# Interleaved row layout and new DMA split for the query/key stacks, with a new schedule for the early cross-attention max tiles

A Trainium2 kernel in raw Bass, reviewed for correctness before it was run.

## The reference

~~~python
import numpy as np
import jax
import jax.numpy as jnp
def _softmax(x, axis=-1):
    return jax.nn.softmax(x, axis=axis)
def _gelu(x):
    return jax.nn.gelu(x, approximate=True)
def _silu(x):
    return jax.nn.silu(x)
def _sigmoid(x):
    return jax.nn.sigmoid(x)
def _layernorm(x, axis=-1, eps=1e-05):
    m = jnp.mean(x, axis=axis, keepdims=True)
    v = jnp.var(x, axis=axis, keepdims=True)
    return (x - m) / jnp.sqrt(v + eps)
def _scatter_add(tgt, idx, src, axis=0):
    return tgt.at[idx].add(src)
def _segment_sum(src, seg, n):
    return jax.ops.segment_sum(src, seg, n)
kernel_name = 'mk_xattn_seq_d1_seqx_r4_994c63'
def setup_inputs(seed: int=0):
    np.random.seed(seed)
    _w = jnp.asarray
    def _rec_inputs():
        import jax
        import jax.numpy as jnp
        _rk = jax.random.key(seed)
        x = -0.0002928 + 1 * jax.random.normal(jax.random.fold_in(_rk, 1), (4, 1024, 256), jnp.float32)
        _lenS = 1024 - jax.random.randint(jax.random.fold_in(_rk, 7), (4,), 0, max(1, 1024 // 4) + 1, jnp.int32)
        _lenS2 = 154 - jax.random.randint(jax.random.fold_in(_rk, 8), (4,), 0, max(1, 154 // 4) + 1, jnp.int32)
        _ctx_1024P = jax.random.normal(jax.random.fold_in(_rk, 11), (4, 16, 256), jnp.float32)
        _ctx_1024c = jax.random.dirichlet(jax.random.fold_in(_rk, 511), 0.3 * jnp.ones((16,), jnp.float32), (4, 154))
        _ctx_1024t = jnp.einsum('bsk,bkd->bsd', _ctx_1024c, _ctx_1024P)
        _ctx_1024t = _ctx_1024t * jax.lax.rsqrt(jnp.mean(jnp.square(_ctx_1024t)) + 1e-12) * 0.953939
        ctx_1024 = -1.39393e-06 + 0.999914 * (_ctx_1024t + 0.3 * jax.random.normal(jax.random.fold_in(_rk, 611), (4, 154, 256), jnp.float32))
        return (x, ctx_1024)
    x, ctx_1024 = _rec_inputs()
    def _L0_xattn_setup():
        import jax, jax.numpy as jnp
        import numpy as np
        D_MODEL = 256
        N_HEADS = 16
        D_K = D_MODEL // N_HEADS
        D_FFN = 1024
        EPS = 1e-06
        NEG_INF = -1000000000.0
        def _ln(x, scale, bias):
            mu = jnp.mean(x, axis=-1, keepdims=True)
            var = jnp.mean(jnp.square(x - mu), axis=-1, keepdims=True)
            return (x - mu) * jax.lax.rsqrt(var + EPS) * scale + bias
        def _attend(q, k, v, mask):
            scale = jax.lax.rsqrt(jnp.asarray(D_K, q.dtype))
            logits = jnp.einsum('bhqd,bhkd->bhqk', q, k) * scale
            if mask is not None:
                logits = jnp.where(mask, logits, jnp.asarray(NEG_INF, logits.dtype))
            w = jax.nn.softmax(logits.astype(jnp.float32), axis=-1).astype(q.dtype)
            return jnp.einsum('bhqk,bhkd->bhqd', w, v)
        def _heads(t, B, L):
            return jnp.transpose(t.reshape(B, L, N_HEADS, D_K), (0, 2, 1, 3))
        key = jax.random.key(seed)
        ks = jax.random.split(key, 16)
        B, L = (2, 512)
        s = lambda fan_in: 1.0 / np.sqrt(fan_in)
        return {'x': jax.random.normal(ks[0], (B, L, D_MODEL), jnp.float32), 'encoder_output': jax.random.normal(ks[1], (B, L, D_MODEL), jnp.float32), 'W_qkv': jax.random.normal(ks[2], (D_MODEL, 3 * D_MODEL), jnp.float32) * s(D_MODEL), 'W_self_out': jax.random.normal(ks[3], (D_MODEL, D_MODEL), jnp.float32) * s(D_MODEL), 'W_q': jax.random.normal(ks[4], (D_MODEL, D_MODEL), jnp.float32) * s(D_MODEL), 'W_kv': jax.random.normal(ks[5], (D_MODEL, 2 * D_MODEL), jnp.float32) * s(D_MODEL), 'W_cross_out': jax.random.normal(ks[6], (D_MODEL, D_MODEL), jnp.float32) * s(D_MODEL), 'W1': jax.random.normal(ks[7], (D_MODEL, D_FFN), jnp.float32) * s(D_MODEL), 'b1': jnp.zeros((D_FFN,), jnp.float32), 'W2': jax.random.normal(ks[8], (D_FFN, D_MODEL), jnp.float32) * s(D_FFN), 'b2': jnp.zeros((D_MODEL,), jnp.float32), 'ln1_scale': jnp.ones((D_MODEL,), jnp.float32), 'ln1_bias': jnp.zeros((D_MODEL,), jnp.float32), 'ln2_scale': jnp.ones((D_MODEL,), jnp.float32), 'ln2_bias': jnp.zeros((D_MODEL,), jnp.float32), 'ln3_scale': jnp.ones((D_MODEL,), jnp.float32), 'ln3_bias': jnp.zeros((D_MODEL,), jnp.float32)}
    _L0_xattn_all = _L0_xattn_setup()
    _L0_xattn_in = {k: v for k, v in _L0_xattn_all.items() if k in ('W_qkv', 'W_self_out', 'W_q', 'W_kv', 'W_cross_out', 'W1', 'b1', 'W2', 'b2', 'ln1_scale', 'ln1_bias', 'ln2_scale', 'ln2_bias', 'ln3_scale', 'ln3_bias')}
    del _L0_xattn_all
    return {'x': x, 'ctx_1024': ctx_1024, 'L0_xattn_W_qkv': _L0_xattn_in['W_qkv'], 'L0_xattn_W_self_out': _L0_xattn_in['W_self_out'], 'L0_xattn_W_q': _L0_xattn_in['W_q'], 'L0_xattn_W_kv': _L0_xattn_in['W_kv'], 'L0_xattn_W_cross_out': _L0_xattn_in['W_cross_out'], 'L0_xattn_W1': _L0_xattn_in['W1'], 'L0_xattn_b1': _L0_xattn_in['b1'], 'L0_xattn_W2': _L0_xattn_in['W2'], 'L0_xattn_b2': _L0_xattn_in['b2'], 'L0_xattn_ln1_scale': _L0_xattn_in['ln1_scale'], 'L0_xattn_ln1_bias': _L0_xattn_in['ln1_bias'], 'L0_xattn_ln2_scale': _L0_xattn_in['ln2_scale'], 'L0_xattn_ln2_bias': _L0_xattn_in['ln2_bias'], 'L0_xattn_ln3_scale': _L0_xattn_in['ln3_scale'], 'L0_xattn_ln3_bias': _L0_xattn_in['ln3_bias']}
def reference(x, ctx_1024, L0_xattn_W_qkv, L0_xattn_W_self_out, L0_xattn_W_q, L0_xattn_W_kv, L0_xattn_W_cross_out, L0_xattn_W1, L0_xattn_b1, L0_xattn_W2, L0_xattn_b2, L0_xattn_ln1_scale, L0_xattn_ln1_bias, L0_xattn_ln2_scale, L0_xattn_ln2_bias, L0_xattn_ln3_scale, L0_xattn_ln3_bias):
    import jax
    import jax.numpy as jnp
    def _L0_xattn_ref(x, encoder_output, W_qkv, W_self_out, W_q, W_kv, W_cross_out, W1, b1, W2, b2, ln1_scale, ln1_bias, ln2_scale, ln2_bias, ln3_scale, ln3_bias):
        import jax, jax.numpy as jnp
        import numpy as np
        D_MODEL = 256
        N_HEADS = 16
        D_K = D_MODEL // N_HEADS
        D_FFN = 1024
        EPS = 1e-06
        NEG_INF = -1000000000.0
        def _ln(x, scale, bias):
            mu = jnp.mean(x, axis=-1, keepdims=True)
            var = jnp.mean(jnp.square(x - mu), axis=-1, keepdims=True)
            return (x - mu) * jax.lax.rsqrt(var + EPS) * scale + bias
        def _attend(q, k, v, mask):
            scale = jax.lax.rsqrt(jnp.asarray(D_K, q.dtype))
            logits = jnp.einsum('bhqd,bhkd->bhqk', q, k) * scale
            if mask is not None:
                logits = jnp.where(mask, logits, jnp.asarray(NEG_INF, logits.dtype))
            w = jax.nn.softmax(logits.astype(jnp.float32), axis=-1).astype(q.dtype)
            return jnp.einsum('bhqk,bhkd->bhqd', w, v)
        def _heads(t, B, L):
            return jnp.transpose(t.reshape(B, L, N_HEADS, D_K), (0, 2, 1, 3))
        B, L, _ = x.shape
        Ls = encoder_output.shape[1]
        nx = _ln(x, ln1_scale, ln1_bias)
        qkv = nx @ W_qkv
        q, k, v = (_heads(qkv[..., i * D_MODEL:(i + 1) * D_MODEL], B, L) for i in range(3))
        causal = jnp.tril(jnp.ones((L, L), jnp.bool_))[None, None]
        ctx = _attend(q, k, v, causal)
        attn = jnp.transpose(ctx, (0, 2, 1, 3)).reshape(B, L, D_MODEL) @ W_self_out
        x = x + attn
        nx = _ln(x, ln2_scale, ln2_bias)
        q = _heads(nx @ W_q, B, L)
        kv = encoder_output @ W_kv
        k = _heads(kv[..., :D_MODEL], B, Ls)
        v = _heads(kv[..., D_MODEL:], B, Ls)
        ctx = _attend(q, k, v, None)
        attn = jnp.transpose(ctx, (0, 2, 1, 3)).reshape(B, L, D_MODEL) @ W_cross_out
        x = x + attn
        nx = _ln(x, ln3_scale, ln3_bias)
        ffn = jax.nn.relu(nx @ W1 + b1) @ W2 + b2
        return x + ffn
    x = _L0_xattn_ref(x, ctx_1024, L0_xattn_W_qkv, L0_xattn_W_self_out, L0_xattn_W_q, L0_xattn_W_kv, L0_xattn_W_cross_out, L0_xattn_W1, L0_xattn_b1, L0_xattn_W2, L0_xattn_b2, L0_xattn_ln1_scale, L0_xattn_ln1_bias, L0_xattn_ln2_scale, L0_xattn_ln2_bias, L0_xattn_ln3_scale, L0_xattn_ln3_bias)
    return x
_drawn_inputs = setup_inputs
def setup_inputs(seed=0):
    import zlib
    import numpy as np
    out = dict(_drawn_inputs(seed))
    spreads = {'L0_xattn_b1': (0.0, 0.1),
     'L0_xattn_b2': (0.0, 0.1),
     'L0_xattn_ln1_scale': (1.0, 0.2),
     'L0_xattn_ln1_bias': (0.0, 0.1),
     'L0_xattn_ln2_scale': (1.0, 0.2),
     'L0_xattn_ln2_bias': (0.0, 0.424),
     'L0_xattn_ln3_scale': (1.0, 0.2),
     'L0_xattn_ln3_bias': (0.0, 0.1)}
    factors = {}
    for name, (base, spread) in spreads.items():
        noise = np.random.default_rng([zlib.crc32(name.encode()), seed]).standard_normal(out[name].shape)
        drawn = base * np.exp(spread * noise) if base else spread * noise
        out[name] = jnp.asarray(drawn.astype(out[name].dtype))
    for name, factor in factors.items():
        out[name] = (out[name] * factor).astype(out[name].dtype)
    return out
~~~

## The kernel before

This version passed the check below.

Parts that the change does not touch are left out, as marked.

~~~python
from contextlib import ExitStack
import concourse.bass as bass
from concourse import mybir
ALU = mybir.AluOpType
ACT = mybir.ActivationFunctionType
AX = mybir.AxisListType
F32 = mybir.dt.float32
BF16 = mybir.dt.bfloat16
F32R = mybir.dt.float32r
P = 128
EPS = 1e-6
MASKED = -1e30
LOWEST = -3e38
def decoder_block_kernel(
    nc, x, ctx_in, w_qkv, w_self_out, w_q, w_kv, w_cross_out, w1, b1, w2, b2,
    ln1_s, ln1_b, ln2_s, ln2_b, ln3_s, ln3_b, out,
):
    B, L, D = x.shape
    LX = ctx_in.shape[1]
    F = w1.shape[1]
    H, DK = 16, 16
    SCALE = float(DK) ** -0.5
    KC = D // P
    FC = F // P
    HF = 512
    TT = HF // P
    NV = DK + 1
    KPX = LX // 2
    NPART = 2
    HALF = P // 2
    KROWS = HALF - NPART
    RUNS = {"q": ((0, 0, 2, True), (2, 1, 1, False)), "k": ((0, 0, 2, False), (2, 0, 1, False))}
    def dram(name, shape, dt):
        return nc.dram_tensor(name, shape, dt, kind="Internal").ap()
    q_parts = dram("q_parts", (2 * B, NPART, P, L), F32)
    k_parts = dram("k_parts", (2 * B, NPART, P, L), F32)
    v_aug = dram("v_aug", (B, L, H * NV), F32)
    qx_parts = dram("qx_parts", (2 * B, NPART, P, L), F32)
    kx_parts = dram("kx_parts", (2, NPART, P, 2 * P * B), F32)
    vx_aug = dram("vx_aug", (B, LX, H * NV), F32)
    self_ctx = dram("self_ctx", (2 * B, P, L), F32)
    cross_ctx = dram("cross_ctx", (2 * B, P, L), F32)
    x1_dram = dram("x1_dram", (B, L, D), F32)
    def one(ap, i):
        return ap[bass.ds(i, 1)]
    def tokens(ap, b, hf):
        return one(ap, b).rearrange("b (h t p) d -> p (b h) t d", p=P, t=TT)[:, hf]
    with ExitStack() as ctx:
        def sb(name, shape, dt=F32):
            return ctx.enter_context(nc.sbuf_tensor(name, shape, dt))
        def sem(name):
            return ctx.enter_context(nc.semaphore(name))
        bank = ctx.enter_context(nc.psum_tensor("bank", [P, 8, HF], F32))
        wqkv_sb = sb("wqkv_sb", [P, KC, 3 * D])
        wso_sb = sb("wso_sb", [P, KC, D])
        wq_sb = sb("wq_sb", [P, KC, D])
        wkv_sb = sb("wkv_sb", [P, KC, 2 * D])
        wco_sb = sb("wco_sb", [P, KC, D])
        with ExitStack() as early:
            def sb_early(name, shape):
                return early.enter_context(nc.sbuf_tensor(name, shape, F32R))
            wqk_hi, wqk_lo = sb_early("wqk_hi", [P, KC, 2 * D]), sb_early("wqk_lo", [P, KC, 2 * D])
            wv_hi, wv_lo = sb_early("wv_hi", [P, KC, D]), sb_early("wv_lo", [P, KC, D])
            wkx_hi, wkx_lo = sb_early("wkx_hi", [P, KC, D]), sb_early("wkx_lo", [P, KC, D])
        w1_sb = sb("w1_sb", [P, KC, F])
        w2_sb = sb("w2_sb", [P, FC, D])
        b1_sb = sb("b1_sb", [P, FC])
        b2_sb = sb("b2_sb", [P, D])
        lns_sb = sb("lns_sb", [P, 3, KC])
        lnb_sb = sb("lnb_sb", [P, 3, KC])
        ident = sb("ident", [P, P])
        eye, below = sb("eye", [P, 3 * HALF], BF16), sb("below", [P, P], BF16)
        minus_half = sb("minus_half", [P, TT])
        eps_sb = sb("eps_sb", [P, TT])
        rs = sb("rs", [P, 2, 16])
        xt = sb("xt", [P, 2, TT, D])
        VCOLS = (L // P) * 8 * NV + 32 - NV
# ... lines 78 to 95 left out
        with ExitStack() as room:
            def sb_room(name, shape, dt=F32):
                return room.enter_context(nc.sbuf_tensor(name, shape, dt))
            NPT = 16
# ... lines 100 to 118 left out
        HRING = 4
# ... lines 120 to 149 left out
        A, C, E = Dense("A", False, 8), Dense("C", True, 4), Dense("E", True, 0)
# ... lines 151 to 164 left out
        class Attention:
            def __init__(self, n, causal, nk, nkb, qp, kp_dram, v_dram, out_dram, s_banks, acc, m_banks,
                         units_at, turn_at, weigh_at, sums_at, invert_at, back_at, divide_at):
                self.units_at, self.turn_at, self.weigh_at = units_at, turn_at, weigh_at
                self.sums_at, self.invert_at, self.back_at, self.divide_at = sums_at, invert_at, back_at, divide_at
                self.causal, self.nkb, self.nk = causal, nkb, nk
                self.q_dram, self.k_dram, self.v_dram, self.out_dram = qp, kp_dram, v_dram, out_dram
                self.s_banks, self.acc, self.m_banks = s_banks, acc, m_banks
                self.SB, self.AB, self.MB = len(s_banks), len(acc), len(m_banks)
                self.steps = []
                for hf in range(2):
                    for kb in range(4 * (hf + 1) if causal else nkb):
                        lo = max(HF * hf, P * kb) if causal else HF * hf
                        self.steps.append((hf, kb, lo, HF * (hf + 1) - lo))
                self.NS = len(self.steps)
                self.tiles = []
                if causal:
                    for qb in range(8):
                        for k0 in range(0, P * (qb + 1), HF):
                            keys = min(P * (qb + 1) - k0, HF)
                            m = min(HF // keys, 2)
                            self.tiles += [(range(8 * i + qb, 8 * (i + m), 8), k0, keys, k0 // HF) for i in range(0, 2, m)]
                else:
                    m = HF // self.nk
                    self.tiles += [(range(y, min(y + m, 16)), 0, self.nk, 0) for y in range(0, 16, m)]
                self.MT = len(self.tiles)
                self.M0 = sum(gap < turn_at for gap in units_at)
                self.last = [max(s for s in range(self.NS) if self.steps[s][0] == hf) for hf in range(2)]
                self.diag = [s for s in range(self.NS) if causal and P * self.steps[s][1] >= HF * self.steps[s][0]]
                self.ND = 2 * len(self.diag)
                self.stack_in = [sem(f"{n}_stack_in{w}") for w in range(4)]
                self.v_in = [sem(f"{n}_v_in{c}") for c in range(2)]
                self.m_ready = sem(f"{n}_m_ready")
                self.m_free = sem(f"{n}_m_free")
                if causal:
                    self.mxc_ready = sem(f"{n}_mxc_ready")
                    self.exp_seen = sem(f"{n}_exp_seen")
                    self.mask_done = sem(f"{n}_mask_done")
                self.nm_hi = sem(f"{n}_nm_hi")
                self.rows_in = [sem(f"{n}_rows_in{i}") for i in range(2)]
                self.st_ready = sem(f"{n}_st_ready")
                self.exp_done = sem(f"{n}_exp_done")
                self.pv_done = sem(f"{n}_pv_done")
                self.acc_free = sem(f"{n}_acc_free")
                self.rs_done = sem(f"{n}_rs_done")
                self.oN_done = sem(f"{n}_oN_done")
                self.oC_ready = [sem(f"{n}_oC_ready{i}") for i in range(2)]
                self.oC_stored = [sem(f"{n}_oC_stored{i}") for i in range(2)]
            def tile_use(self, v, n):
                if isinstance(v, int) and v == 0:
                    return n
                return (self.MT + 1) * v + n - (n < self.M0)
            def turn_use(self, v):
                return (self.MT + 1) * (v + 1) - 1 + self.M0 * (v < 4 * B - 1)
        SA = Attention("S", True, L, L // P, q_parts, k_parts, v_aug, self_ctx, [0, 1, 2], [3], [(4, 5), (6, 7)],
                       units_at=(1, 7, 7, 13, 13, 17, 21, 23, 28, 30, 34, 34, 38, 38, 44, 45, 47, 49, 52, 54), turn_at=2,
                       weigh_at=(4, 0, 1, 1, 2, 1, 1, 1, 1, 1, 0, 2),
                       sums_at=(8, 1), invert_at=(10, 3), back_at=(14, 14), divide_at=(5, 4))
        XA = Attention("X", False, LX, 2, qx_parts, kx_parts, vx_aug, cross_ctx, [0, 1, 4], [5], [(2, 3), (6, 7)],
                       units_at=(0, 8, 9, 11, 15, 17), turn_at=4, weigh_at=(1, 0, 3, 2),
                       sums_at=(5, 1), invert_at=(5, 2), back_at=(6, 5), divide_at=(3, 1))
        EARLY_UNITS, EARLY_SLOTS, EARLY_FROM = 2, 12, 20
        n_slots = 6 * EARLY_SLOTS - EARLY_FROM
        early_slots = [[]] * EARLY_FROM + [
            [(x // SA.MT, x % SA.MT) for x in range(2 * SA.MT * i // n_slots, 2 * SA.MT * (i + 1) // n_slots)]
            for i in range(n_slots)]
        EARLY_X = {3: (1,), 4: (1, 3), 5: (1, 3), 6: (0, 2, 3), 7: (0, 1, 2, 3)}
        LATE_X = 6
        places_x = [(n, j) for n in EARLY_X for j in EARLY_X[n]]
        early_x = {place: divmod(x, XA.MT) for x, place in enumerate(places_x)}
        assert len(places_x) == 2 * XA.MT and LATE_X == 2 * B - 2
        def ring_x(n):
            return 1 if n < LATE_X else 2
        def tokens_bank(n):
            return 6 if n < LATE_X else 4
        PROJECT_AT = (1, 2)
        def score_bank(a, use):
            at = use - 4 * a.NS * (4 * B - 2)
            if at < 0:
                return a.s_banks[use % a.SB]
            x, y = a.m_banks[1]
            return [y, *(a.s_banks[(use - at + c) % a.SB] for c in range(a.SB)), x][at % 5]
        def score_free(a, use):
            at = use - 4 * a.NS * (4 * B - 2)
            return a.SB + use + 1 - (a.SB if at < 0 else 4 if at < 5 else 5)
        LAG = 2
        TAIL = LAG + 1
        PROBS_STEPS = NPT // 4
        def order_heads(copy, dst, src, c, done):
            for k in range(KC):
                for j in range(2):
                    copy(ordered(dst, k, c, j), heads(src, k, c, j)).then_inc(done, 1)
        def ordered(w, k, c, j):
            return w[:, k, P * c:P * c + P].rearrange("p (g j d a) -> p j g d a", g=2, j=2, d=DK)[:, j]
        def heads(w, k, c, j):
            return w[:, k, P * c:P * c + P].rearrange("p (a j g d) -> p j g d a", g=2, j=2, d=DK)[:, j]
        def keys_of(a, v):
            width = a.nkb * P
            at = 0 if a.causal else width * (v // 4)
            return k_st[v % 4][:, :, at:at + width]
        def unit_banks(a, use, ring):
            x, y = a.m_banks[use % ring]
            return bank[:, x:y + 1, :]
# ... lines 268 to 275 left out
        def _(sp):
            def load_x(ph, src, b, hf):
                sp.dma_start(xt[:, hf], tokens(src, b, hf)).then_inc(ph.x_in[hf], 16)
            def load_ctx(b):
                sp.dma_start(cx[:, :, :], one(ctx_in, b).rearrange("b (k p) d -> p (b k) d", p=KPX)).then_inc(cx_in, 16)
            for s in range(8):
                sp.sem_inc(A.parts_stored[s], 16)
# ... lines 283 to 288 left out
            with nc.allow_non_contiguous_dma(reason="vectors of 256 and 1024 elements"):
                for i, (s, z) in enumerate(((ln1_s, ln1_b), (ln2_s, ln2_b), (ln3_s, ln3_b))):
                    sp.dma_start(lns_sb[:, i, :], s.rearrange("(k p) -> p k", p=P)).then_inc(w_in, 16)
                    sp.dma_start(lnb_sb[:, i, :], z.rearrange("(k p) -> p k", p=P)).then_inc(w_in, 16)
# ... lines 293 to 296 left out
            sp.dma_start(b2_sb[:, :], b2.partition_broadcast(P)).then_inc(w_late, 16)
            for dst, src in ((wso_sb, w_self_out), (wq_sb, w_q), (wco_sb, w_cross_out)):
                sp.dma_start(dst[:, :, :], src.rearrange("(k p) n -> p k n", p=P)).then_inc(w_late, 16)
            def store_a(b, more, ahead, then=None):
                for hf in range(2):
                    for s in range(4):
                        if then and s == 2:
                            then(hf)
                        dst = (q_parts, k_parts)[s // 2]
                        sp.wait_ge(A.lo_ready, 10 + 10 * b + 4 * hf + s + 1)
                        sp.dma_start(one(dst, 2 * b + s % 2).rearrange("u s p t -> p (u s) t")[:, :, HF * hf:HF * hf + HF],
                                     parts[:, hf, s].bitcast(F32)).then_inc(A.parts_stored[4 * hf + s], 16)
                    sp.wait_ge(v_evac, 2 + 5 * b + 2 * hf + 2)
                    sp.dma_start(tokens(v_aug, b, hf),
                                 vst[:, hf].rearrange("p t h e -> p t (h e)")).then_inc(v_stored[hf], 16)
                    if ahead:
                        sp.wait_ge(A.nx_ready, 2 * b + 2 + hf + 1)
                        load_x(A, x, b + 2, hf)
                if more:
                    sp.wait_ge(ctp_ready, b + 1)
                    load_ctx(b + 1)
                for c in range(2):
                    sp.wait_ge(A.lo_ready, 10 + 10 * b + 8 + c + 1)
                    sp.dma_start(one(kx_parts, c).rearrange("u s p t -> p (u s) t")[:, :, 2 * P * b:2 * P * b + 2 * P],
                                 partsx[:, c].bitcast(F32)).then_inc(px_stored[c], 16)
                sp.wait_ge(v_evac, 2 + 5 * b + 5)
                sp.dma_start(one(vx_aug, b).rearrange("b (k p) e -> p (b k) e", p=KPX),
                             vstx[:, :].rearrange("p k h e -> p k (h e)")).then_inc(vx_stored, 16)
            for hf in range(2):
                sp.wait_ge(A.nx_ready, hf + 1)
                load_x(A, x, 1, hf)
            sp.wait_ge(ones_ok, 7)
            for b in range(B - 3):
                store_a(b, True, True)
            def load_stacks(a, v0, b, sides="qk"):
                w, u = v0 % 4, v0 // 2 + 2 * b
                for side, st, src in (("q", q_st, a.q_dram), ("k", k_st, a.k_dram)):
                    for j in range(2):
                        for r, first, count, repeated in RUNS[side] if side in sides else ():
                            rows = one(src, u).rearrange("u s (g j d a) t -> d (u s) g j (a t)", g=2, j=2, d=DK)[:, :, w % 2, j]
                            rows = (rows[:, first:first + 1].to_broadcast([DK, count, 2 * L]) if repeated
                                    else rows[:, first:first + count])
                            p0 = HALF * j + DK * r
                            sp.dma_start(st[w][p0:p0 + DK * count, :, :].bitcast(F32),
                                         rows.rearrange("d s (i t) -> d s i t", i=2)).then_inc(a.stack_in[w], 16)
            def load_values(a, v0, b):
                c = v0 % 4 // 2
                src = one(a.v_dram, v0 // 4 + b)
                if a.causal:
                    sp.dma_start(v_cur[c][:, 0:a.nkb * 8 * NV].rearrange("p (k e) -> p k e", k=a.nkb),
                                 src.rearrange("b (k p) (c e) -> p (b k) c e", p=P, c=2)[:, :, c]).then_inc(a.v_in[c], 16)
                else:
                    src = src.rearrange("b t (c e) -> t (b c) e", c=2)[:, c]
                    for k, (t0, t1) in enumerate(((0, P), (P, a.nk))):
                        sp.dma_start(v_cur[c][0:t1 - t0, 8 * NV * k:8 * NV * k + 8 * NV], src[t0:t1]).then_inc(a.v_in[c], 16)
            def rows(a, v0, b):
                par = v0 % 2
                sp.wait_ge(a.m_free, a.turn_use(v0) + 4 * b * (a.MT + 1) + 1)
                for j in range(2):
                    for c in range(NPART):
                        row = HALF * j + KROWS + c
                        sp.dma_start(q_st[v0 % 4][row:row + 1, :, :].rearrange("s a (q t) -> s (a q) t", t=P).bitcast(F32),
                                     nm[16 * j:16 * j + 16, par, c, :].bitcast(F32)).then_inc(a.rows_in[par], 16)
            def first_stacks(hf):
                if hf == 0:
                    for s in range(8):
                        sp.wait_ge(A.parts_stored[s], 16 + 16)
                    sp.wait_ge(ones_ok, 2)
                    load_stacks(SA, 0, 0)
            def second_stacks(hf):
                if hf == 0:
                    sp.wait_ge(st_filled, 2)
                    load_stacks(SA, 1, 0)
            def third_stacks(hf):
                if hf == 0:
                    rows(SA, 0, 0)
                    sp.wait_ge(st_filled, 4)
                    load_stacks(SA, 2, 0)
                else:
                    load_values(SA, 1, 0)
            store_a(B - 3, True, True, first_stacks)
            store_a(B - 2, True, False, second_stacks)
            store_a(B - 1, False, False, third_stacks)
            for s in range(8):
                sp.wait_ge(A.parts_stored[s], 16 + 16 * B)
# ... lines 382 to 385 left out
            def attention(a, then, ahead, behind=lambda w: None):
                def store(v0, b):
                    u = v0 // 2 + 2 * b
                    for hf in range(2):
                        sp.wait_ge(a.oC_ready[hf], 1 + u + 1)
                        sp.dma_start(one(a.out_dram, u).rearrange("u p t -> p (u t)")[:, HF * hf:HF * hf + HF],
                                     oC[:, hf]).then_inc(a.oC_stored[hf], 16)
                def window(v0, b):
                    v = v0 + 4 * b
                    if v0 + 3 < 4 * B and (v0 or a is SA):
                        if v0:
                            sp.wait_ge(a.st_ready, 4 * a.NS * v)
                        else:
                            sp.wait_ge(st_filled, 6)
                        load_stacks(a, v0 + 3, b, "qk" if a.causal else "q")
                    if v0 + 1 < 4 * B:
                        rows(a, v0 + 1, b)
                    if v0 + 3 < 4 * B and v0 % 2 == 0:
                        sp.wait_ge(a.pv_done, PROBS_STEPS + a.NS * v)
# ... lines 405 to 422 left out
                store(4 * B - 1, 0)
            def load_dense(ph, src, cdram, b, hf):
                load_x(ph, src, b, hf)
                sp.dma_start(cT[:, hf], cdram[bass.ds(2 * b, 2)].rearrange("c p t -> p c t")[:, :, HF * hf:HF * hf + HF]
                             ).then_inc(ph.x_in[hf], 16)
            def first_c():
                for hf in range(2):
                    load_dense(C, x, self_ctx, 0, hf)
                for dst, src in ((w1_sb, w1), (w2_sb, w2)):
                    sp.dma_start(dst[:, :, :], src.rearrange("(k p) n -> p k n", p=P)).then_inc(w_ffn, 16)
            for s in range(2):
                sp.sem_inc(x1_stored[s], 16)
# ... lines 435 to 441 left out
            def ahead_c():
                for hf in range(2):
                    sums_c(0, hf, True)
                sp.wait_ge(k_spare, 2)
                for v in range(2):
# ... lines 447 to 451 left out
            def products_c(b, hf):
                for c in range(2):
                    sp.wait_ge(C.lo_ready, 2 + 2 * (2 * b + hf) + c + 1)
                    sp.dma_start(one(qx_parts, 2 * b + c).rearrange("u s p t -> p (u s) t")[:, :, HF * hf:HF * hf + HF],
                                 parts_c[:, hf, c].bitcast(F32)).then_inc(C.parts_stored[2 * hf + c], 16)
            for hf in range(2):
                sums_c(1, hf, True)
                products_c(0, hf)
            for hf in range(2):
                sp.wait_ge(SA.oC_stored[hf], 16 + 16 * 2 * B)
            sums_c(2, 0, True)
            for s in range(4):
                sp.wait_ge(C.parts_stored[s], 16 + 16)
            load_stacks(XA, 0, 0, "q")
            products_c(1, 0)
            sums_c(2, 1, True)
            products_c(1, 1)
            load_stacks(XA, 1, 0, "q")
            for hf in range(2):
                sums_c(3, hf, False)
                products_c(2, hf)
                keys_x(2 + hf)
                if hf:
                    load_stacks(XA, 2, 0, "q")
            products_c(3, 0)
            rows(XA, 0, 0)
            products_c(3, 1)
            sp.wait_ge(v_spare, 2)
# ... lines 480 to 491 left out
            FIRST_E = (5, 7, 9, 11)
            def first_e(w):
# ... lines 494 to 496 left out
                if w in FIRST_E:
                    hf, part = divmod(FIRST_E.index(w), 2)
                    if part:
                        load_c(0, hf)
                    else:
                        load_x(E, x1_dram, 0, hf)
            for hf in range(2):
                sp.sem_inc(y_stored[hf], 16)
            attention(XA, lambda: None, lambda: None, first_e)
            def store_e(b, left):
                for hf in range(2):
                    n = 2 * b + hf
                    if left > hf:
                        sp.wait_ge(E.xn_done, 2 + 2 * n + 4)
                        load_c(b + 1 + hf, 1 - hf)
                    for t0, t1 in ((0, TT),) if left or not hf else ((0, 2), (2, TT)):
                        sp.wait_ge(y_done, 2 + 2 * n + t1 // 2)
                        sp.dma_start(tokens(out, b, hf)[:, t0:t1],
                                     xn[:, hf, t0:t1]).then_inc(y_stored[hf], 16)
                    if left:
                        load_x(E, x1_dram, b + 1, hf)
            sp.wait_ge(E.xn_done, 2 + 2)
            load_c(1, 0)
            for b in range(B - 2):
                store_e(b, 2)
            store_e(B - 2, 1)
            store_e(B - 1, 0)
            for hf in range(2):
                sp.wait_ge(y_stored[hf], 16 + 16 * B + 16 * hf)
        @block.tensor
        def _(pe):
            def transposes(ph, n, hf, b0):
                pe.wait_ge(ph.nx_ready, n + 1)
                for k in range(KC):
                    for t in range(TT):
                        last = pe.transpose(bank[:, b0 + k, P * t:P * t + P], nx[:, hf, t, P * k:P * k + P], ident[:, :])
                    last.then_inc(ph.tp_ready, 1)
            def project(dst, w, cols, src):
                for k in range(KC):
                    last = pe.matmul(dst, w[:, k, cols], src[:, k, :], start=(k == 0), stop=(k == KC - 1))
                return last
            def product(dst, terms, between=None):
                for j, (a_hi, a_lo, b_hi, b_lo) in enumerate(terms):
                    if between and j:
                        between(j - 1)
                    pe.matmul(dst, a_hi, b_lo, start=(j == 0), stop=False)
                    pe.matmul(dst, a_lo, b_hi, start=False, stop=False)
                    last = pe.matmul(dst, a_hi, b_hi, start=False, stop=(j == len(terms) - 1))
                return last
            def max_tile(a, v0, b, n, ring):
                v, w = v0 + 4 * b, v0 % 4
                blocks, k0, keys, _ = a.tiles[n]
                use, banks = a.tile_use(v, n), unit_banks(a, a.tile_use(v0, n), ring)
                if n == 0:
                    pe.wait_ge(a.stack_in[w], 16 * 8 * (v0 // 4 + 1) if a.causal else 16 * 4 * (v0 // 4 + 2))
                if v0 or n >= ring:
                    pe.wait_ge(a.m_free, use - ring + 1)
                for y, (i, qb) in enumerate(divmod(x, 8) for x in blocks):
                    masked = a.causal and k0 + keys == P * (qb + 1)
                    for j in range(2):
                        h0 = HALF * j
                        last = pe.matmul(banks[:, j, keys * y:keys * y + keys], q_st[w][h0:h0 + KROWS, i, P * qb:P * qb + P],
                                         keys_of(a, v0)[h0:h0 + KROWS, i, k0:k0 + keys], start=True, stop=not masked)
                    if masked:
                        end = keys * y + keys
                        for e0, width in ((HALF, P), (0, HALF)):
                            for j in range(2):
                                h0 = HALF * j
                                last = pe.matmul(banks[:, j, end - width:end], eye[h0:h0 + HALF, e0:e0 + P],
                                                 below[h0:h0 + HALF, 0:width], start=False, stop=width == HALF)
                last.then_inc(a.m_ready, 1)
            def turn(a, v0, b, ring):
                v, par = v0 + 4 * b, v0 % 2
                use, m = a.turn_use(v0) + 4 * b * (a.MT + 1), a.m_banks[a.turn_use(v0) % ring][0]
                if a.causal:
                    pe.wait_ge(a.mxc_ready, v + 1)
                pe.wait_ge(a.m_free, use - (min(a.M0, ring - 1) if v0 < 4 * B - 1 else 0))
                src = mxc[:, par] if a.causal else mx[:, par, 0]
                pe.transpose(bank[0:32, m, 0:P], src, ident[:, :]).then_inc(a.m_ready, 1)
            def first_tiles(a, tiles, ring):
                for v, n in tiles:
                    max_tile(a, v, 0, n, ring)
                    if v == 1 and n == a.M0 - 1:
                        turn(a, 0, 0, ring)
            pe.wait_ge(w_in, 16 * 8)
            pe.wait_ge(consts_ok, 1)
            def values_a(b, hf, i, ahead, between):
                if ahead:
                    pe.wait_ge(A.nxT_ready, KC * (2 * b + hf + 1) + i + 1)
                for t in range(2 * i, 2 * i + 2):
                    last = product(bank[:, i, D * (t % 2):D * (t % 2) + D],
# ... lines 588 to 593 left out
            def dense_a(b, more, early=None):
# ... lines 595 to 597 left out
                for hf in range(2):
                    n = 2 * b + hf
                    ahead = hf == 0 or more
                    pe.wait_ge(nxT_low_a, KC * n + KC)
                    for s in range(4):
                        if s == 3:
                            pe.wait_ge(w_low_a, 2 * KC)
                        else:
                            pe.wait_ge(w_low_first, 2 * KC * (s + 1))
                        use, j = 10 * b + 4 * hf + s, 2 * s if s < 3 else 8
                        pe.wait_ge(A.lo_ready, 10 + use - 1)
                        product(bank[:, 2 + s % 2], [(wqk_hi[:, k, P * s:P * s + P], wqk_lo[:, k, P * s:P * s + P],
# ... lines 610 to 643 left out
            for b in range(B - 3):
                dense_a(b, True)
            pe.wait_ge(eyes_ok, 4)
            for i in range(3):
                dense_a(B - 3 + i, i < 2, early_slots[2 * EARLY_SLOTS * i:2 * EARLY_SLOTS * (i + 1)])
            def attention(a, ahead):
                pe.sem_inc(a.pv_done, PROBS_STEPS)
                def scores(v0, b, s, i):
# ... lines 652 to 659 left out
                    if use == 4 * a.NS * (4 * B - 2) + 4:
                        pe.wait_ge(a.m_free, (a.MT + 1) * 4 * B)
                    rows = slice(HALF * (i % 2), HALF * (i % 2) + HALF)
                    pe.matmul(bank[:, score_bank(a, use), 0:n], keys_of(a, v0)[rows, i // 2, P * kb:P * kb + P],
                              q_st[w][rows, i // 2, lo:lo + n], start=True, stop=True).then_inc(a.st_ready, 1)
                def weigh(v0, b, s):
                    v, w = v0 + 4 * b, v0 % 4
                    hf, kb, lo, n = a.steps[s]
                    if s == 0 and w % 2 == 0:
                        pe.wait_ge(a.v_in[w // 2], (16 if a.causal else 32) * (v0 // 4 + b + 1))
                    if kb == 0:
                        pe.wait_ge(a.acc_free, 2 + 2 * v + hf - a.AB + 1)
                    if s in a.diag:
                        pe.wait_ge(a.mask_done, a.ND * v + 2 * a.diag.index(s) + 2)
                    else:
                        pe.wait_ge(a.exp_done, a.SB + 4 * (a.NS * v + s) + 4)
                    for i in range(4):
# ... lines 677 to 682 left out
                def slot(q, b):
                    v0, s = q // a.NS, q % a.NS
                    for i in range(5):
                        if i == (a.weigh_at[s] if v0 < 4 * B - 2 else 4) and 0 <= q - LAG < 4 * B * a.NS:
                            weigh((q - LAG) // a.NS, b, (q - LAG) % a.NS)
                        if 5 * s + i == a.turn_at and v0 + 1 < 4 * B:
# ... lines 689 to 738 left out
            for b in range(B - 1):
                dense_c(b, True)
            dense_c(B - 1, False)
            pe.wait_ge(C.lo_ready, 2 + 2 * 2 * B)
            pe.wait_ge(SA.acc_free, 2 + 2 * 4 * B)
# ... lines 744 to 761 left out
            def dense_e(b, more):
                for hf in range(2):
                    n = 2 * b + hf
                    ahead = hf == 0 or more
                    pe.wait_ge(nxT_low, 2 * n + 2)
                    for f in range(FC):
# ... lines 768 to 777 left out
                    for i in range(2):
                        pe.wait_ge(y_done, 2 + 2 * n + i - 1)
                        for t in range(2 * i, 2 * i + 2):
                            if t == 0:
                                part_in(0)
                            last = product(bank[:, 6 + i, D * (t % 2):D * (t % 2) + D],
                                           [(hT_hi[:, f, P * t:P * t + P], hT_lo[:, f, P * t:P * t + P], w2_hi[:, f, :], w2_lo[:, f, :])
                                            for f in range(FC)], (lambda f: part_in(f + 1)) if t == 0 else None)
                        last.then_inc(f_ready, 1)
                        if i == 0 and ahead:
# ... lines 788 to 794 left out
        def _(act):
# ... lines 796 to 799 left out
            def scaled(ph, i, n, hf, b0):
                for k in range(KC):
                    act.wait_ge(ph.tp_ready, 2 * n + k + 1)
                    act.activation(nxT[:, hf, k, :], bank[:, b0 + k, :], ACT.Identity, bias=lnb_sb[:, i, k:k + 1],
                                   scale=lns_sb[:, i, k:k + 1]).then_inc(ph.nxT_ready, 1)
            def high(ph, use, dst, src):
                act.wait_ge(ph.p_ready, use + 1)
                act.copy(dst, src).then_inc(ph.hi_ready, 1)
            def values_a(b, hf, i):
                act.wait_ge(v_ready, 5 * b + 2 * hf + i + 1)
# ... lines 810 to 862 left out
            def attention(a, ahead):
                def slot(q, b):
# ... lines 865 to 871 left out
                    if a is SA and q < PROBS_STEPS:
                        for part in range(2):
                            act.wait_ge(A.parts_stored[2 * q + part], 16 + 16 * B)
                    if a is XA and q == 2:
                        act.wait_ge(C.lo_ready, 2 + 2 * 2 * B)
# ... lines 877 to 932 left out
        def _(dve):
            fill_stacks(dve, 0, ones_ok)
            dve.memset(vst[:, :, :, :, DK:NV].rearrange("p a t h e -> p (a t h) e"), 1.0).then_inc(ones_ok, 1)
            dve.memset(vstx[:, :, :, DK:NV].rearrange("p k h e -> p (k h) e"), 1.0).then_inc(ones_ok, 1)
            dve.memset(mx[:, :, :, :].rearrange("p a b c -> p (a b c)"), LOWEST).then_inc(ones_ok, 1)
            dve.memset(nx_mem[:, 2 * VCOLS - 32 + NV:2 * VCOLS], 0.0).then_inc(ones_ok, 1)
# ... lines 939 to 945 left out
            for a in (SA, XA):
                dve.sem_inc(a.acc_free, 2)
                for hf in range(2):
                    dve.sem_inc(a.oC_ready[hf], 1)
            def moments(ph, src, n, hf):
                if src is xn:
                    dve.wait_ge(ph.xn_done, 2 + 2 * n + 2)
# ... lines 953 to 959 left out
                last.then_inc(ph.var_ready, 1)
            def normalize(ph, src, n, hf):
                dve.wait_ge(ph.rstd_ready, n + 1)
                for t in range(TT):
                    last = dve.tensor_scalar(nx[:, hf, t, :], src[:, hf, t, :], mv[:, hf, t, 0:1], rstd[:, hf, t:t + 1],
                                             ALU.subtract, ALU.mult)
                last.then_inc(ph.nx_ready, 1)
            def low(ph, use, part, src):
                dve.wait_ge(ph.hi_ready, use + 1)
                dve.tensor_tensor(part[:, 1, :], src, part[:, 0, :].bitcast(F32), ALU.subtract).then_inc(ph.lo_ready, 1)
            def max_tile(a, v0, b, n, ring):
                v, par = v0 + 4 * b, v0 % 2
# ... lines 972 to 1046 left out
            def attention(a, ahead):
# ... lines 1048 to 1052 left out
                def invert(v0, b, hf):
                    n = 2 * (v0 + 4 * b) + hf
                    dve.wait_ge(a.acc_free, 2 + n + 1)
                    dve.reciprocal(rs[:, hf, :], oT[:, hf, :, DK]).then_inc(a.rs_done, 1)
                def turn_back(v0, b, hf):
                    v, u = v0 + 4 * b, v0 // 2 + 2 * b
# ... lines 1059 to 1200 left out
        def _(pool):
# ... lines 1202 to 1209 left out
            for j in range(2):
                pool.affine_select(out=eye[:, HALF:P], in_=eye[:, HALF:P], compare_op=ALU.not_equal, fill=1.0, base=HALF * j,
                                   pattern=[[1, HALF]], channel_multiplier=-1).then_inc(eyes_ok, 1)
                pool.wait_ge(eyes_ok, j + 1)
            for j in range(2):
# ... lines 1215 to 1262 left out
            def attention(a, ahead):
# ... lines 1264 to 1271 left out
                def divide(v0, b, hf):
# ... lines 1273 to 1276 left out
                    pool.tensor_tensor(oN[:, hf, :, DK * g:DK * g + DK], oT[:, hf, :, 0:DK],
                                       rs[:, hf, :].unsqueeze(2).to_broadcast([P, 16, DK]), ALU.mult).then_inc(a.oN_done, 1)
                def slot(q, b):
                    v0, s = q // a.NS, q % a.NS
# ... lines 1281 to 1339 left out
_PRE = "L0_xattn_"
_INS = ["x", "ctx_1024"] + [_PRE + n for n in (
    "W_qkv", "W_self_out", "W_q", "W_kv", "W_cross_out", "W1", "b1", "W2", "b2",
    "ln1_scale", "ln1_bias", "ln2_scale", "ln2_bias", "ln3_scale", "ln3_bias")]
def kernel(**inputs):
# ... lines 1345 to 1350 left out
    for name in _INS:
        a = _np.ascontiguousarray(inputs[name])
        arrays[f"in_{name}_dram"] = a
        args.append(nc.dram_tensor(f"in_{name}_dram", a.shape, _mybir.dt.from_np(a.dtype), kind="ExternalInput").ap())
    shape = arrays["in_x_dram"].shape
    args.append(nc.dram_tensor("out_0_dram", shape, _mybir.dt.float32, kind="ExternalOutput").ap())
# ... lines 1357 to 1360 left out
~~~

## The change

Each query or key stack is now filled mostly by DMAs that write every fourth partition, instead of two runs per half. The feature row that would land on the running-max row moves to spare row 3. `stack_in` thresholds are computed from the number of transfers per side. The first six of the twelve early cross-attention max tiles are moved to later dense-C slots, starting at unit 4, so the first query stack has longer to arrive.

~~~diff
--- before.py
+++ after.py
@@ -28,9 +28,10 @@
     KPX = LX // 2
     NPART = 2
     HALF = P // 2
     KROWS = HALF - NPART
-    RUNS = {"q": ((0, 0, 2, True), (2, 1, 1, False)), "k": ((0, 0, 2, False), (2, 0, 1, False))}
+    PARTS = {"q": (0, 0, 1), "k": (0, 1, 0)}
+    TRANSFERS = {"q": 4, "k": 5}
     def dram(name, shape, dt):
         return nc.dram_tensor(name, shape, dt, kind="Internal").ap()
     q_parts = dram("q_parts", (2 * B, NPART, P, L), F32)
     k_parts = dram("k_parts", (2 * B, NPART, P, L), F32)
@@ -227,9 +228,9 @@
         n_slots = 6 * EARLY_SLOTS - EARLY_FROM
         early_slots = [[]] * EARLY_FROM + [
             [(x // SA.MT, x % SA.MT) for x in range(2 * SA.MT * i // n_slots, 2 * SA.MT * (i + 1) // n_slots)]
             for i in range(n_slots)]
-        EARLY_X = {3: (1,), 4: (1, 3), 5: (1, 3), 6: (0, 2, 3), 7: (0, 1, 2, 3)}
+        EARLY_X = {4: (1, 3), 5: (1, 3), 6: (0, 1, 2, 3), 7: (0, 1, 2, 3)}
         LATE_X = 6
         places_x = [(n, j) for n in EARLY_X for j in EARLY_X[n]]
         early_x = {place: divmod(x, XA.MT) for x, place in enumerate(places_x)}
         assert len(places_x) == 2 * XA.MT and LATE_X == 2 * B - 2
@@ -330,16 +331,18 @@
                 store_a(b, True, True)
             def load_stacks(a, v0, b, sides="qk"):
                 w, u = v0 % 4, v0 // 2 + 2 * b
                 for side, st, src in (("q", q_st, a.q_dram), ("k", k_st, a.k_dram)):
-                    for j in range(2):
-                        for r, first, count, repeated in RUNS[side] if side in sides else ():
-                            rows = one(src, u).rearrange("u s (g j d a) t -> d (u s) g j (a t)", g=2, j=2, d=DK)[:, :, w % 2, j]
-                            rows = (rows[:, first:first + 1].to_broadcast([DK, count, 2 * L]) if repeated
-                                    else rows[:, first:first + count])
-                            p0 = HALF * j + DK * r
-                            sp.dma_start(st[w][p0:p0 + DK * count, :, :].bitcast(F32),
-                                         rows.rearrange("d s (i t) -> d s i t", i=2)).then_inc(a.stack_in[w], 16)
+                    for r, part in enumerate(PARTS[side]) if side in sides else ():
+                        rows = src[u, part].rearrange("(g r i) t -> g r i t", g=2, i=2)[w % 2]
+                        if r < 2 or side == "q":
+                            sp.dma_start(st[w][r:P:4, :, :].bitcast(F32), rows).then_inc(a.stack_in[w], 16)
+                        else:
+                            for j in range(2):
+                                sp.dma_start(st[w][HALF * j + r:HALF * j + HALF - 4:4, :, :].bitcast(F32),
+                                             rows[DK * j:DK * j + DK - 1]).then_inc(a.stack_in[w], 16)
+                        if r == 2:
+                            sp.dma_start(st[w][3:P:HALF, :, :].bitcast(F32), rows[DK - 1:2 * DK:DK]).then_inc(a.stack_in[w], 16)
             def load_values(a, v0, b):
                 c = v0 % 4 // 2
                 src = one(a.v_dram, v0 // 4 + b)
                 if a.causal:
@@ -547,9 +550,10 @@
                 v, w = v0 + 4 * b, v0 % 4
                 blocks, k0, keys, _ = a.tiles[n]
                 use, banks = a.tile_use(v, n), unit_banks(a, a.tile_use(v0, n), ring)
                 if n == 0:
-                    pe.wait_ge(a.stack_in[w], 16 * 8 * (v0 // 4 + 1) if a.causal else 16 * 4 * (v0 // 4 + 2))
+                    n_q, n_k = TRANSFERS["q"], TRANSFERS["k"]
+                    pe.wait_ge(a.stack_in[w], 16 * (n_q * (v0 // 4 + 1) + n_k * (v0 // 4 + 1 if a.causal else 1)))
                 if v0 or n >= ring:
                     pe.wait_ge(a.m_free, use - ring + 1)
                 for y, (i, qb) in enumerate(divmod(x, 8) for x in blocks):
                     masked = a.causal and k0 + keys == P * (qb + 1)
~~~

## The check

The check is the build for the chip, then a run in the instruction-level simulator with its race detector on. The run must end, and the outputs must be finite and agree with the reference within bounds. The ways it can end:

A. it passes
B. a data race: two accesses to the same memory (SBUF, PSUM or DRAM) that nothing orders, a PSUM bank conflict among them
C. a semaphore race: a wait that different increments can meet, or an increment or clear that is not ordered with a wait and can change what the wait sees
D. deadlock or hang: instructions wait on each other for ever, whether the build finds the cycle, the simulator stops, or the run times out
E. NaN or inf turns up in an output or on the way
F. wrong values: finite, but they differ from the reference by more than the check allows
G. a read of memory that was never written or still holds another tile's data, or an access out of bounds
H. the build refuses the kernel: no space, an operand or instruction that the hardware rules do not allow, or a check of the builder such as low-precision accumulation
I. the chip stops the program with an error

## The review, before the run

**Stack layout.** The source `"(g r i) t -> g r i t"` has r = 16j + d, so `st[w][r:P:4]` puts feature d of half j on row 64j + 4d + r. `PARTS` gives q (0,0,1) and k (0,1,0), the same three products as before. At r = 2, d = 15 the row is 62, which is `KROWS`, the max row.
- For k, the slice `HALF*j+2 : HALF*j+60 : 4` has 15 rows, matching `rows[DK*j:DK*j+DK-1]`. Row 62 is left alone.
- Feature 15 goes to rows 3 and 67, matching `rows[DK-1:2*DK:DK]` (15 and 31).
- For q, row 62 is written and later overwritten by `rows()`. `max_tile` reads only `h0:h0+KROWS`, so it never sees the temporary value.

**Row 62 ordering.** `rows()` waits on `m_free` past the turn. The turn follows max tiles that waited for the whole stack. The next load into that stack waits on `st_ready`, after the scores that consumed the rows. Safe.

**Unwritten rows.** The remaining rows 4d+3 depend on `fill_stacks`, whose body is not shown. Two increments per stack pair suggest one full memset each for q and k. Probably safe.

**`stack_in` counts.** q issues 3 + 1 = 4 transfers and k issues 2 + 2 + 1 = 5, agreeing with `TRANSFERS`. SA waits for 144 per round. XA loads keys once and waits for 16·(4·(v0//4+1)+5). No subset of transfers reaches the total.

**DMA form.** The partition step is in the leading dimension, and the DMA page of the Trainium skill objects only to later dimensions that step partitions. The interleaved writes touch disjoint partitions. A builder refusal of the stepped slice is a small risk.

**Early tiles.** The count is 2+2+4+4 = 12 = 2·6, so the assert holds. Tiles 0–5 of window 0 move later. Window 1 and the turn stay at (6,2), so nothing is requested before its load.

**Ring change, the least trusted place.** `ring_x(n)` is 1 below unit 6 and 2 from there. `unit_banks` picks `a.m_banks[use % ring]`, and the guard is `pe.wait_ge(a.m_free, use - ring + 1)`.

Before the change:
- Uses 0–4 ran at ring 1, all in banks (2,3).
- Use 5 at (6,0) was the first at ring 2. It took `m_banks[1]` = (6,7) and waited for `m_free` ≥ 4.
- Use 6 returned to (2,3) after `m_free` ≥ 5, so use 4 had been read.

After the change:
- Uses 0–3 run at ring 1. Use 3 at (5,3) writes (2,3).
- Use 4 at (6,0) is the first at ring 2, and 4 % 2 = 0, so it also takes (2,3).
- Its guard is `m_free` ≥ 4 − 2 + 1 = 3, which shows only that uses 0–2 were read.
- Use 3 itself already waited for `m_free` ≥ 3 under ring 1, so use 4's wait adds nothing.

TensorE may therefore overwrite banks 2 and 3 with `start=True` while VectorE is still reducing use 3. The ring-2 formula assumes the previous tile sits in the other pair. That holds only if the first ring-2 use is odd; it was 5 and is now 4. Later uses are sound: use 5 takes (6,7), use 6 waits for `m_free` ≥ 5, and the turn at use 7 waits for 6.

The PSUM page of the Trainium skill says a TensorE write and a VectorE read of the same bank and quadrant need a semaphore between them. A hidden dense-C wait on later VectorE work could order them by accident. The likely ones (`C.lo_ready`, the normalized input for unit 6) concern work that VectorE probably does before the (5,3) reduction. That is an inference from partial code.

**Numerics.** The same products are summed in another row order, which is negligible.

Chances: A 0.27, B 0.56, C 0.01, D 0.03, E 0.01, F 0.04, G 0.02, H 0.05, I 0.01.

Forecast: B.

## The result

The version failed with a data race.

~~~text
PsumBankConflict: PSUM bank conflict (core 0): DVE READ(bank) and the earlier PE WRITE(bank) both use PSUM bank 2, partitions 0-31, and nothing orders them: the earlier instruction is PE instruction #4077 and engine DVE is only synchronized with PE instructions through #4064. Two engines may not access one 2048-byte PSUM bank within the same 32-partition quadrant at the same time, reads included and whether or not their bytes overlap (here partitions 0-127 on PE and 0-127 on DVE): the bank is one single-ported RAM per partition and the hardware does not arbitrate. On trn2 the NEFF runs to completion and NRT reports TRAINIUM_NC_ERROR_TYPE_PSUM_COLLISION (NRT_EXEC_COMPLETED_WITH_ERR, code 1004), a colliding read can return corrupted data and a colliding Activation or DVE write is mostly dropped; measured for every pairing of a PE write, an Activation read or write and a DVE read or write in one block, clean across quadrants and across banks. Order the two with a semaphore wait, or put them on different banks. (neuron-cc's scheduler fences such pairs, in a pass concourse does not run; Tile serializes the accesses to each PSUM bank.)
Prior Instruction I-6571 :  PE Matmult out=[dt.float32@bank_set+1332:[[4096, 128], [1, 154]]] in=[dt.float32r@k_st0_set+1024:[[2048, 62], [1, 154]], dt.float32r@q_st0_set+1792:[[2048, 62], [1, 128]]] start_tensor_calc=True stop_tensor_calc=True tile_size=(64, 128) tile_position=(0, 0) 
Current Instruction I-14295 : DVE TensorReduce wait:S[X_m_ready]>=4 out=[dt.float32@mx_set+9:[[128, 128], [16, 2], [1, 3]]] in=[dt.float32@bank_set+1024:[[4096, 128], [512, 2], [154, 3], [1, 154]]] op=AluOpType.max axis=AxisListType.X  update:S[X_m_free]++1
~~~

## The repair

A later version passed the same check. Against the failing version:

~~~diff
--- before.py
+++ after.py
@@ -223,19 +223,19 @@
                        sums_at=(8, 1), invert_at=(10, 3), back_at=(14, 14), divide_at=(5, 4))
         XA = Attention("X", False, LX, 2, qx_parts, kx_parts, vx_aug, cross_ctx, [0, 1, 4], [5], [(2, 3), (6, 7)],
                        units_at=(0, 8, 9, 11, 15, 17), turn_at=4, weigh_at=(1, 0, 3, 2),
                        sums_at=(5, 1), invert_at=(5, 2), back_at=(6, 5), divide_at=(3, 1))
         EARLY_UNITS, EARLY_SLOTS, EARLY_FROM = 2, 12, 20
         n_slots = 6 * EARLY_SLOTS - EARLY_FROM
         early_slots = [[]] * EARLY_FROM + [
             [(x // SA.MT, x % SA.MT) for x in range(2 * SA.MT * i // n_slots, 2 * SA.MT * (i + 1) // n_slots)]
             for i in range(n_slots)]
-        EARLY_X = {4: (1, 3), 5: (1, 3), 6: (0, 1, 2, 3), 7: (0, 1, 2, 3)}
+        EARLY_X = {4: (1, 3), 5: (0, 1, 3), 6: (0, 2, 3), 7: (0, 1, 2, 3)}
         LATE_X = 6
         places_x = [(n, j) for n in EARLY_X for j in EARLY_X[n]]
         early_x = {place: divmod(x, XA.MT) for x, place in enumerate(places_x)}
         assert len(places_x) == 2 * XA.MT and LATE_X == 2 * B - 2
         def ring_x(n):
             return 1 if n < LATE_X else 2
         def tokens_bank(n):
             return 6 if n < LATE_X else 4
         PROJECT_AT = (1, 2)
~~~

## Why

The fault is the new `EARLY_X` line combined with the change of ring at unit 6. `ring_x(n)` is 1 for units below `LATE_X = 6` and 2 from there. A tile's pair is `a.m_banks[use % ring]` with `m_banks` = (2,3), (6,7). Its guard is `pe.wait_ge(a.m_free, use - ring + 1)`. With ring 2 the guard covers the tile two uses back. That is enough only if the tile one use back sat in the other pair.

`places_x` for the failing version begins (4,1), (4,3), (5,1), (5,3), (6,0). `XA.MT` is 6, since 512 // 154 = 3 blocks fit in a tile and 16 blocks are needed. Uses 0 to 5 are therefore tiles 0 to 5 of window 0.

- Use 3 at (5,3) has ring 1. It writes banks (2,3) after `m_free` ≥ 3.
- Use 4 at (6,0) has ring 2, and 4 % 2 = 0. It writes banks (2,3) again, and its guard is 4 − 2 + 1 = 3.

The guard of use 4 is already met when use 3 starts. Nothing makes TensorE wait for the reduction of use 3.

The message names exactly these two tiles:

- **The reader.** The reduction waits for `X_m_ready` ≥ 4, so it serves use 3. It reads from `bank_set+1024`, the start of bank 2, with a step of 512 into bank 3. It writes `mx_set+9`, the first block of tile 3.
- **The writer.** The matmul writes `bank_set+1332`, which is bank 2 plus 308 = 2·154, the third block of a tile. Its operands are `k_st0_set+1024` (i = 1) and `q_st0_set+1792` (i = 1, qb = 6). That is block 8 + 6 = 14, the last block of tile 4.

In the simulator's order the write of tile 4 came before the read of tile 3. VectorE knew only PE instructions through #4064, and the write was #4077. The race also shows that ring 2 was in force for tile 4, although the call site is among the lines left out. Ring 1 would have demanded `m_free` ≥ 4 and ordered the two.

The version before had the same formula, but its first ring-2 tile was use 5 at (6,0). That use took (6,7), and use 6 returned to (2,3) after `m_free` ≥ 5.

The repair changes only `EARLY_X`, moving one place from (6,1) to (5,0). Places now begin (4,1), (4,3), (5,0), (5,1), (5,3), (6,0).

- Use 4 at (5,3) has ring 1 and waits for `m_free` ≥ 4.
- Use 5 at (6,0) has ring 2 and takes (6,7).
- Use 6 at (6,2) takes (2,3) after `m_free` ≥ 5, that is after use 4 has been reduced.

This removes the unordered pair rather than hiding it. It does not make the ring switch safe for other schedules: an even first ring-2 use that follows ring-1 uses would leave the same gap in the guard, and the `assert` checks only the tile count and `LATE_X`. By the formula, an assert that the first ring-2 use is odd would refuse such a schedule, and a wait for `m_free` ≥ use on that tile would order it after the tile before (neither was run).

The new stack layout, `PARTS`, `TRANSFERS` and the `stack_in` threshold are unchanged in the repaired version, which passed. They have no part in the fault. The evidence does not settle how often real timing would bring the two accesses together.

## On a chip

Yes, if the timing brings them together: the Trainium skill's page "PSUM — Partial Sum Buffer" says the hardware does not arbitrate a TensorE write against a VectorE read of one bank and quadrant, raises the collision error (status 1004), and can return wrong data to the reader. If tile 4's writes finished before the read began (the message puts the named write earlier but does not say that it had finished), the code implies that the maxima of tile 3 would silently be taken from scores of tile 4; no chip run is shown.

## The review in hindsight

The review was right in letter and cause. The deciding step was comparing guards across the switch of ring: use 4 needs `m_free` ≥ 3, and "Use 3 itself already waited for `m_free` ≥ 3 under ring 1, so use 4's wait adds nothing." It then stated the hidden condition, that the first ring-2 use must be odd, and noted that it had gone from 5 to 4. The repair restores 5.

It kept open that a wait in the left-out lines could order the two by accident, and leaned against it. The run confirmed that nothing did. Its checks of the stack layout and the transfer counts also held, since both survive in the version that passed.

## What to carry to other kernels

When a ring of buffers changes length partway, work out the slot and the wait value for the last uses under the old length and for the first uses under the new one, at least until the new ring has gone round once. A guard of `use - ring + 1` assumes that the preceding `ring - 1` uses occupied the other slots, and the place of the switch (here its parity) decides whether they did. Moving entries in a schedule table can shift that parity while an assert on the total count still passes.
